# Attention's probability-times-value product: the closing key tile of each query chunk, with its buffers, semaphore counts and waits

A Trainium2 kernel in raw Bass, reviewed for correctness before it was run.

## The reference

~~~python
import numpy as np
import jax
import jax.numpy as jnp
def _softmax(x, axis=-1):
    return jax.nn.softmax(x, axis=axis)
def _gelu(x):
    return jax.nn.gelu(x, approximate=True)
def _silu(x):
    return jax.nn.silu(x)
def _sigmoid(x):
    return jax.nn.sigmoid(x)
def _layernorm(x, axis=-1, eps=1e-05):
    m = jnp.mean(x, axis=axis, keepdims=True)
    v = jnp.var(x, axis=axis, keepdims=True)
    return (x - m) / jnp.sqrt(v + eps)
def _scatter_add(tgt, idx, src, axis=0):
    return tgt.at[idx].add(src)
def _segment_sum(src, seg, n):
    return jax.ops.segment_sum(src, seg, n)
kernel_name = 'mk_adaln_d1_jaxref_r8_361d2b'
def setup_inputs(seed: int=0):
    np.random.seed(seed)
    _w = jnp.asarray
    def _L0_attn_setup():
        import jax, jax.numpy as jnp
        import numpy as np
        import math
        B, T, E = (2, 256, 256)
        G, QPG, D = (4, 4, 128)
        def sinusoidal_pe(t, d, dtype):
            pos = jnp.arange(t, dtype=jnp.float32)[:, None]
            i = jnp.arange(0, d, 2, dtype=jnp.float32)
            inv_freq = jnp.exp(-(jnp.log(10000.0) * i / d))
            ang = pos * inv_freq
            pe = jnp.zeros((t, d), dtype=jnp.float32)
            pe = pe.at[:, 0::2].set(jnp.sin(ang)).at[:, 1::2].set(jnp.cos(ang))
            return pe.astype(dtype)
        key = jax.random.key(seed)
        ks = jax.random.split(key, 6)
        s = lambda fan_in: 1.0 / math.sqrt(fan_in)
        return {'x': jax.random.normal(ks[0], (B, T, E), dtype=jnp.float32), 'wq': jax.random.uniform(ks[1], (E, G * QPG * D), jnp.float32, -s(E), s(E)), 'bq': jax.random.uniform(ks[2], (G * QPG * D,), jnp.float32, -s(E), s(E)), 'wkv': jax.random.uniform(ks[3], (E, 2 * G * D), jnp.float32, -s(E), s(E)), 'bkv': jax.random.uniform(ks[4], (2 * G * D,), jnp.float32, -s(E), s(E)), 'wo': jax.random.uniform(ks[5], (G * QPG * D, E), jnp.float32, -s(G * QPG * D), s(G * QPG * D))}
    _L0_attn_in = _L0_attn_setup()
    def _L0_ffn_setup():
        import jax, jax.numpy as jnp
        import numpy as np
        NUM_EXPERTS_PER_TOK = 2
        key = jax.random.key(seed)
        k1, k2, k3, k4 = jax.random.split(key, 4)
        B, S, D, O, E = (4, 256, 256, 256, 8)
        x = jax.random.normal(k1, (B, S, D), dtype=jnp.float32)
        gate_w = jax.random.normal(k2, (E, D), dtype=jnp.float32) * (1.0 / np.sqrt(D))
        expert_w = jax.random.normal(k3, (E, O, D), dtype=jnp.float32) * (1.0 / np.sqrt(D))
        expert_b = jax.random.normal(k4, (E, O), dtype=jnp.float32) * 0.01
        return {'x': x, 'gate_w': gate_w, 'expert_w': expert_w, 'expert_b': expert_b}
    _L0_ffn_in = _L0_ffn_setup()
    _L0_c = _w((lambda *s: np.random.randn(*s).astype(np.float32) * 0.05)(2, 256))
    _L0_wmod = _w((lambda *s: np.random.randn(*s).astype(np.float32) * 0.05)(256, 6 * 256) * 256 ** (-0.5))
    _d = {'L0_attn_x': _L0_attn_in['x'], 'L0_attn_wq': _L0_attn_in['wq'], 'L0_attn_bq': _L0_attn_in['bq'], 'L0_attn_wkv': _L0_attn_in['wkv'], 'L0_attn_bkv': _L0_attn_in['bkv'], 'L0_attn_wo': _L0_attn_in['wo'], 'L0_ffn_gate_w': _L0_ffn_in['gate_w'], 'L0_ffn_expert_w': _L0_ffn_in['expert_w'], 'L0_ffn_expert_b': _L0_ffn_in['expert_b'], 'L0_c': _L0_c, 'L0_wmod': _L0_wmod}
    _x0 = _d['L0_attn_x']
    _d['L0_attn_x'] = jax.random.normal(jax.random.fold_in(jax.random.key(seed), 1), (2, 1024, 256), dtype=_x0.dtype)
    del _x0
    return _d
def reference(L0_attn_x, L0_attn_wq, L0_attn_bq, L0_attn_wkv, L0_attn_bkv, L0_attn_wo, L0_ffn_gate_w, L0_ffn_expert_w, L0_ffn_expert_b, L0_c, L0_wmod):
    def _L0_attn_ref(x, wq, bq, wkv, bkv, wo):
        import jax, jax.numpy as jnp
        import numpy as np
        import math
        B, T, E = (2, 256, 256)
        G, QPG, D = (4, 4, 128)
        def sinusoidal_pe(t, d, dtype):
            pos = jnp.arange(t, dtype=jnp.float32)[:, None]
            i = jnp.arange(0, d, 2, dtype=jnp.float32)
            inv_freq = jnp.exp(-(jnp.log(10000.0) * i / d))
            ang = pos * inv_freq
            pe = jnp.zeros((t, d), dtype=jnp.float32)
            pe = pe.at[:, 0::2].set(jnp.sin(ang)).at[:, 1::2].set(jnp.cos(ang))
            return pe.astype(dtype)
        b, t, e = x.shape
        q = (x @ wq + bq).reshape(b, t, G, QPG, D).transpose(0, 2, 3, 1, 4)
        kv = (x @ wkv + bkv).reshape(b, t, G, 1, 2 * D).transpose(0, 2, 3, 1, 4)
        k, v = (kv[..., :D], kv[..., D:])
        pe = sinusoidal_pe(t, D, x.dtype)
        q = q + pe
        k = k + pe
        scores = jnp.einsum('bgqtd,bgksd->bgqts', q, k) / math.sqrt(D)
        causal = jnp.tril(jnp.ones((t, t), dtype=bool))
        scores = jnp.where(causal, scores, -jnp.inf)
        probs = jax.nn.softmax(scores, axis=-1)
        out = jnp.einsum('bgqts,bgksd->btgqd', probs, v).reshape(b, t, G * QPG * D)
        return out @ wo
    def _L0_ffn_ref(x, gate_w, expert_w, expert_b):
        import jax, jax.numpy as jnp
        import numpy as np
        NUM_EXPERTS_PER_TOK = 2
        B, S, D = x.shape
        xf = x.reshape(B * S, D)
        gate_logits = xf @ gate_w.T
        top_vals, top_idx = jax.lax.top_k(gate_logits, NUM_EXPERTS_PER_TOK)
        w = jax.nn.softmax(top_vals.astype(jnp.float32), axis=-1).astype(x.dtype)
        y_all = jnp.einsum('td,eod->teo', xf, expert_w) + expert_b[None, :, :]
        y_sel = jnp.take_along_axis(y_all, top_idx[:, :, None], axis=1)
        out = jnp.sum(y_sel * w[:, :, None], axis=1)
        return out.reshape(B, S, -1)
    x = L0_attn_x
    mod = (_silu(L0_c) @ L0_wmod).reshape(L0_c.shape[0], 6, 1, -1)
    sa, ca, ga, sb, cb, gb = (mod[:, 0], mod[:, 1], mod[:, 2], mod[:, 3], mod[:, 4], mod[:, 5])
    ga = (2 * (ga >= 0) - 1) * jnp.maximum(jnp.abs(ga), 0.25)
    gb = (2 * (gb >= 0) - 1) * jnp.maximum(jnp.abs(gb), 0.25)
    h = _layernorm(x, axis=-1) * (1 + ca) + sa
    x = x + ga * _L0_attn_ref(h, L0_attn_wq, L0_attn_bq, L0_attn_wkv, L0_attn_bkv, L0_attn_wo)
    h = _layernorm(x, axis=-1) * (1 + cb) + sb
    x = x + gb * _L0_ffn_ref(h, L0_ffn_gate_w, L0_ffn_expert_w, L0_ffn_expert_b)
    return x
_drawn_inputs = setup_inputs
def setup_inputs(seed=0):
    import zlib
    import numpy as np
    out = dict(_drawn_inputs(seed))
    spreads = {}
    factors = {'L0_attn_wq': 6.173,
     'L0_attn_bq': 8.0,
     'L0_attn_wkv': 3.393,
     'L0_attn_bkv': 5.693,
     'L0_attn_wo': 3.031,
     'L0_ffn_expert_b': 38.134}
    for name, (base, spread) in spreads.items():
        noise = np.random.default_rng([zlib.crc32(name.encode()), seed]).standard_normal(out[name].shape)
        drawn = base * np.exp(spread * noise) if base else spread * noise
        out[name] = jnp.asarray(drawn.astype(out[name].dtype))
    for name, factor in factors.items():
        out[name] = (out[name] * factor).astype(out[name].dtype)
    return out
~~~

## The kernel before

This version passed the check below.

Parts that the change does not touch are left out, as marked.

~~~python
from contextlib import ExitStack
import numpy as np
import concourse.bass as bass
from concourse import mybir
F32 = mybir.dt.float32
F32R = mybir.dt.float32r
U32 = mybir.dt.uint32
ALU = mybir.AluOpType
ACT = mybir.ActivationFunctionType
AXIS_X = mybir.AxisListType.X
P = 128
B, T, E = 2, 1024, 256
G, QPG, D = 4, 4, 128
HEADS = G * QPG
KE = E // P
NT = T // P
CH = 512
NC = T // CH
TPC = CH // P
EXPERTS, O = 8, 256
EPS = 1e-5
SCALE = float(1.0 / np.sqrt(np.float32(D)))
MASKED = -3.0e38
FREE = 2
MIX = [0, 2, 1, 3, 4, 5, 6, 7]
BANK_READ = [max(MIX.index(2 * i), MIX.index(2 * i + 1)) + 1 for i in range(EXPERTS // 2)]
SA, CA, GA, SB, CB, GB = range(6)
STEPS = [(c, j) for c in range(NC) for j in range((c + 1) * TPC)]
NS = len(STEPS)
PT = 3
LAG = 2
LAST_STEP = [max(q for q in range(NS) if STEPS[q][0] == c) for c in range(NC)]
KEYS_POOL = 4
SECOND_HIDDEN = [2, 5, 6, 7]
FIRST_KEYS = 3
SECOND_MODULATION = [1, 2, 6, 7]
FIRST_TURN = 2
PIECES = []
for _i in range(NT):
    _w = (_i + 1) * P
    if _w <= CH:
        PIECES.append((_i, 0, max(_w, 2 * P), True))
    else:
        _a = CH if _w - CH >= 2 * P else _w - 2 * P
        PIECES += [(_i, 0, _a, False), (_i, _a, _w - _a, True)]
assert len(PIECES) == NS
FIRST_PIECE = [next(q for q in range(NS) if PIECES[q][0] == i) for i in range(NT)]
def score_offset(i):
    w = (i + 1) * P
    return CH - PIECES[FIRST_PIECE[i]][2] if w > CH else 0
def prob_offset(i):
    return P * i * (i + 1) // 2
PROBS = prob_offset(NT)
def position_table():
    f = np.float32
    pos = np.arange(T, dtype=f)[:, None]
    i = np.arange(0, D, 2, dtype=f)
    inv_freq = np.exp(-(np.log(f(10000.0)) * i / f(D))).astype(f)
    ang = (pos * inv_freq).astype(f)
    pe = np.zeros((T, D), f)
    pe[:, 0::2] = np.sin(ang)
    pe[:, 1::2] = np.cos(ang)
    return np.ascontiguousarray(pe.T)
def adaln_block(nc, x, wq, bq, wkv, bkv, wo, gate_w, expert_w, expert_b, c_in, wmod, out):
    ctx = ExitStack()
    with ctx:
        def sem(name):
            return ctx.enter_context(nc.semaphore(name))
        top = [-(-nc.sbuf_base // 64) * 64]
        def at(name, shape, dt, offset):
            return nc.alloc_sbuf_tensor_at(name, shape, dt, offset=offset)
        def sb(name, shape, dt=F32):
            size = int(np.prod(shape[1:])) * 4
            offset = top[0]
            top[0] = -(-(offset + size) // 32) * 32
            assert top[0] <= nc.sbuf_usable_end, (name, top[0], nc.sbuf_usable_end)
            return at(name, shape, dt, offset)
        def here():
            return top[0]
        h_at = here()
        h_hi = sb("h_hi", [P, KE, B * T], F32R)
        h_lo = sb("h_lo", [P, KE, B * T], F32R)
        kv_at = here()
        k_hi = sb("k_hi", [P, G, T], F32R)
        k_lo = sb("k_lo", [P, G, T], F32R)
        v_hi = sb("v_hi", [P, NT, G, D], F32R)
        v_lo = sb("v_lo", [P, NT, G, D], F32R)
        acc_at = here()
        acc = sb("acc", [P, B * NT, E])
        p_at = here()
        probs = [sb(f"probs{i}", [P, PROBS]) for i in range(2)]
        pt_hi = sb("pt_hi", [P, PT, CH], F32R)
        pt_lo = sb("pt_lo", [P, PT, CH], F32R)
        pz_hi = sb("pz_hi", [P, 2 * P], F32R)
        pz_lo = sb("pz_lo", [P, 2 * P], F32R)
        q_at = here()
        q_hi, q_lo = zip(*[(sb(f"q_hi{i}", [P, T], F32R), sb(f"q_lo{i}", [P, T], F32R)) for i in range(2)])
        raw = sb("raw", [P, 2, CH])
        o_at = here()
        o_hi, o_lo = zip(*[(sb(f"o_hi{c}", [P, CH], F32R), sb(f"o_lo{c}", [P, CH], F32R)) for c in range(NC)])
        wq_raw = sb("wq_raw", [P, KE, D])
        wq_at = here()
        wq_hi = [sb(f"wq_hi{i}", [P, KE, D], F32R) for i in range(2)]
        wq_lo = [sb(f"wq_lo{i}", [P, KE, D], F32R) for i in range(2)]
        wo_raw = sb("wo_raw", [P, E])
        wo_hi = [sb(f"wo_hi{i}", [P, E], F32R) for i in range(2)]
        wo_lo = [sb(f"wo_lo{i}", [P, E], F32R) for i in range(2)]
        pos = sb("pos", [P, T])
        v_bias = sb("v_bias", [P, CH])
        ident = sb("ident", [P, P])
# ... lines 111 to 181 left out
        ps_s = ctx.enter_context(nc.psum_tensor("ps_s", [P, 2, T], F32))
        ps_t = ctx.enter_context(nc.psum_tensor("ps_t", [P, 2, CH], F32))
        ps_o = ctx.enter_context(nc.psum_tensor("ps_o", [P, CH], F32))
        ps_m = ctx.enter_context(nc.psum_tensor("ps_m", [P, CH], F32))
        def kv_bank(u):
            return ps_s[:, (u % 4) // 2, (u % 2) * CH:(u % 2 + 1) * CH]
        def raw_of(u):
            return raw[:, u % 2, :]
        x_in = [sem(f"x_in{i}") for i in range(NC + B - 1)]
# ... lines 191 to 239 left out
        def _(sp):
# ... lines 241 to 285 left out
            for i in range(2):
                sp.sem_inc(out_done[i], 16)
            with sp.Fori(0, B * NT // 2 - 1) as it:
                for par in range(2):
# ... lines 290 to 292 left out
            for i in range(2):
                sp.wait_ge(out_done[i], 16 * (B * NT // 2 + 1))
        @block.gpsimd
        def _(pool):
            pool.memset(ident[:, :], 0.0).then_inc(pool_step, 1)
            pool.memset(mask[:, :], 0.0).then_inc(pool_step, 1)
            pool.wait_ge(pool_step, 2)
            pool.affine_select(out=ident[:, :], in_=ident[:, :], compare_op=ALU.not_equal, fill=1.0, base=0,
                               pattern=[[-1, P]], channel_multiplier=1).then_inc(const_set, 1)
            pool.affine_select(out=mask[:, :], in_=mask[:, :], compare_op=ALU.is_ge, fill=MASKED, base=0,
                               pattern=[[-1, P]], channel_multiplier=1).then_inc(const_set, 1)
            pool.memset(ones_row[:, :], 1.0).then_inc(const_set, 1)
            pool.memset(neg_half[:, :], -0.5).then_inc(const_set, 1)
            pool.iota(iota8[:, :], pattern=[[1, EXPERTS]], base=0, channel_multiplier=0,
                      allow_small_or_imprecise_dtypes=True).then_inc(const_set, 1)
            for z in (pz_hi, pz_lo):
                pool.memset(z[:, :].bitcast(F32), 0.0).then_inc(const_set, 1)
            pool.wait_ge(const_set, 4)
            def inverse_deviations(lo, hi, count):
                pool.wait_ge(var_set, count)
                pool.tensor_tensor(rstd[:, lo:hi], var_eps[:, lo:hi], neg_half[:, lo:hi],
                                   ALU.pow).then_inc(rstd_set, 1)
            for c in range(NC):
                inverse_deviations(c * TPC, (c + 1) * TPC, c + 1)
            def cut_wkv(b):
                for i, (hi, lo) in enumerate(((wk_hi, wk_lo), (wv_hi, wv_lo))):
                    for k in range(KE):
                        pool.wait_ge(wkv_hi_set, 4 * b + 2 * i + k + 1)
                        pool.tensor_tensor(lo[:, k, :, :], wkv_raw[:, k, :, i, :], hi[:, k, :, :].bitcast(F32),
                                           ALU.subtract).then_inc(wkv_lo_set, 1)
            def clear_sums(b):
                pool.wait_ge(ht_mm[b], NC * KE)
                pool.memset(acc[:, b * NT:(b + 1) * NT, :], 0.0).then_inc(acc_zero, 1)
            def keys_lo():
                for u in range(KEYS_POOL):
                    c, g = divmod(u, G)
                    part = slice(c * CH, (c + 1) * CH)
                    pool.wait_ge(kv_hi, u + 1)
                    pool.tensor_tensor(k_lo[:, g, part], raw_of(u), k_hi[:, g, part].bitcast(F32),
                                       ALU.subtract).then_inc(k_cut, 1)
                pool.wait_ge(xn_set, NT)
                inverse_deviations(0, NT, NC + 1)
            def values_lo(b):
                for j in range(NT):
                    pool.wait_ge(kv_hi, 16 * b + G * NC + j + 1)
                    pool.tensor_tensor(v_lo[:, j, :, :].rearrange("p g d -> p (g d)"), raw_of(G * NC + j),
                                       v_hi[:, j, :, :].rearrange("p g d -> p (g d)").bitcast(F32),
                                       ALU.subtract).then_inc(v_cut, 1)
            def second_hidden_lo():
                for u in range(NC * KE):
                    c, k = divmod(u, KE)
                    part = slice(T + c * CH, T + (c + 1) * CH)
                    pool.wait_ge(ht_hi[1], u + 1)
                    pool.tensor_tensor(h_lo[:, k, part], h1_raw[:, u % 2, :], h_hi[:, k, part].bitcast(F32),
                                       ALU.subtract).then_inc(ht_lo[1], 1)
            def cut_wq(n, par):
                pool.wait_ge(wq_in, (n + 1) * 16)
                if not (isinstance(n, int) and n < 2):
                    pool.wait_ge(q_mm, n * NC - 2)
                pool.sem_inc(seen_pool, 1)
                pool.tensor_scalar(wq_hi[par][:, :, :], wq_raw[:, :, :], 1.0, 1.0, ALU.mult,
                                   ALU.mult).then_inc(wq_hi_set, 1)
                pool.wait_ge(wq_hi_set, n + 1)
                pool.tensor_tensor(wq_lo[par][:, :, :], wq_raw[:, :, :], wq_hi[par][:, :, :].bitcast(F32),
                                   ALU.subtract).then_inc(wq_cut, 1)
            def cut_wo(n, par):
                pool.wait_ge(wo_in, (n + 1) * 16)
                if not (isinstance(n, int) and n < 2):
                    pool.wait_ge(y_mm, n * 4 - 4)
                pool.sem_inc(seen_pool, 1)
                pool.tensor_scalar(wo_hi[par][:, :], wo_raw[:, :], 1.0, 1.0, ALU.mult,
                                   ALU.mult).then_inc(wo_hi_set, 1)
                pool.wait_ge(wo_hi_set, n + 1)
                pool.tensor_tensor(wo_lo[par][:, :], wo_raw[:, :], wo_hi[par][:, :].bitcast(F32),
                                   ALU.subtract).then_inc(wo_cut, 1)
            def queries_lo(n, par, c):
                part = slice(c * CH, (c + 1) * CH)
                pool.wait_ge(q_hi_set, n * NC + (c + 1))
                pool.tensor_tensor(q_lo[par][:, part], raw[:, c, :], q_hi[par][:, part].bitcast(F32),
                                   ALU.subtract).then_inc(q_lo_set, 1)
            def frame(n, l):
                par = l % 2
# ... lines 375 to 412 left out
            def hidden_lo(n, par):
                pool.wait_ge(h2_hi_set, n + 1)
                pool.tensor_tensor(h2_lo[par][:, :, :], h2[:, par, :, :], h2_hi[par][:, :, :].bitcast(F32),
                                   ALU.subtract).then_inc(h2_lo_set, 1)
            def finish(n, b, par, use):
                pool.wait_ge(out_done[par], use * 16 + 16)
# ... lines 419 to 460 left out
        def _(pe):
            def product(out_ap, a, b, start, stop):
                nc.tensor.matmul(out_ap, a[1], b[0], start=start, stop=False)
                nc.tensor.matmul(out_ap, a[0], b[1], start=False, stop=False)
                return nc.tensor.matmul(out_ap, a[0], b[0], start=False, stop=stop)
            pe.wait_ge(const_set, 4)
            pe.wait_ge(c_in_set, 16)
            nb = HEADS + G
# ... lines 469 to 482 left out
            def turn_normalised(u):
                c, k = divmod(u, KE)
                pe.wait_ge(xn_set, TPC * (c + 1))
                if u >= 2:
                    pe.wait_ge(ht_raw[0], u - 1)
# ... lines 488 to 491 left out
            def turn_second(u):
                c, k = divmod(u, KE)
                pe.wait_ge(xn1_set, TPC * (c + 1))
                if u == 0:
                    pe.wait_ge(q_raw, 4)
# ... lines 497 to 510 left out
            for k in range(KE):
                last = pe.transpose(ps_o[:, 64 + EXPERTS * k:64 + EXPERTS * (k + 1)],
                                    gate_rows[:, k * P:(k + 1) * P], ident[0:EXPERTS, 0:EXPERTS])
            last.then_inc(rows_t, 1)
            pe.matmul(ps_m[:, :], ones_row[0:1, :], vb_row[0:1, :], start=True, stop=True).then_inc(vb_mm, 1)
            def queries(n, par, b, c, bank=ps_m):
                pe.wait_ge(wq_cut, n + 1)
                tokens = slice(b * T + c * CH, b * T + (c + 1) * CH)
                for k in range(KE):
                    last = product(bank[:, :], (wq_hi[par][:, k, :], wq_lo[par][:, k, :]),
                                   (h_hi[:, k, tokens], h_lo[:, k, tokens]), k == 0, k == KE - 1)
                last.then_inc(q_mm, 1)
            def score_piece(n, par, g, q, first):
                i, c0, w, ends = PIECES[q]
                if i % TPC == 0 and q == FIRST_PIECE[i]:
                    pe.wait_ge(q_lo_set, n * NC + (i // TPC + 1))
                if q == FIRST_PIECE[i] and not (first and i < 2):
                    pe.wait_ge(exp_set, n * NT + (i - 1))
                rows = slice(i * P, (i + 1) * P)
                col = score_offset(i) + c0
                keys = slice(c0, c0 + w)
                last = product(ps_s[:, i % 2, col:col + w], (q_hi[par][:, rows], q_lo[par][:, rows]),
                               (k_hi[:, g, keys], k_lo[:, g, keys]), True, True)
                if ends:
                    last.then_inc(s_mm, 1)
            def turn_probs(n, par, q, first):
                c, j = STEPS[q]
                if j == 0:
                    pe.wait_ge(exp_set, n * NT + (c + 1) * TPC)
                if not (first and q < 2):
                    pe.wait_ge(pt_lo_set, n * NS + (q - 1))
                for i in range(max(j, c * TPC), (c + 1) * TPC):
                    p0 = prob_offset(i) + j * P
                    col = (i - c * TPC) * P
                    last = pe.transpose(ps_t[:, q % 2, col:col + P], probs[par][:, p0:p0 + P], ident[:, :])
                last.then_inc(t_mm, 1)
            def weigh_values(n, g, q, first):
                c, j = STEPS[q]
                pe.wait_ge(pt_lo_set, n * NS + (q + 1))
                if j == 0 and not (first and c == 0):
                    pe.wait_ge(o_lo_set, n * NC + c)
                v = (v_hi[:, j, g, :], v_lo[:, j, g, :])
                if q in LAST_STEP:
                    last = product(ps_o[:, CH - 2 * P:CH], v, (pz_hi[:, :], pz_lo[:, :]), False, True)
                else:
                    lo = (max(j, c * TPC) - c * TPC) * P
                    last = product(ps_o[:, lo:CH], v, (pt_hi[:, q % PT, lo:CH], pt_lo[:, q % PT, lo:CH]),
                                   j == 0, False)
                last.then_inc(pv_mm, 1)
            def project(n, par, c, pair):
                if pair == 0:
                    pe.wait_ge(o_lo_set, n * NC + (c + 1))
                    if c == 0:
                        pe.wait_ge(wo_cut, n + 1)
                for i in range(2):
                    rows = slice((2 * pair + i) * P, (2 * pair + i + 1) * P)
                    last = product(ps_m[:, i * E:(i + 1) * E], (o_hi[c][:, rows], o_lo[c][:, rows]),
                                   (wo_hi[par][:, :], wo_lo[par][:, :]), True, True)
                last.then_inc(y_mm, 1)
            def turn_weights(u):
                e2, k = divmod(u, KE)
                if u == 0:
                    pe.wait_ge(we_in, 16)
# ... lines 574 to 590 left out
            def turn_hidden(n, par, bank=None):
# ... lines 592 to 596 left out
                last.then_inc(h2_t, 1)
            def gate(n, par, bank=ps_o):
                pe.wait_ge(h2_set, n * KE + KE)
                if not (isinstance(n, int) and n < 2):
# ... lines 601 to 670 left out
            def keys(b, u):
# ... lines 672 to 678 left out
                if u >= 4:
                    pe.wait_ge(kv_raw, 16 * b + u - 3)
                tokens = slice(b * T + c * CH, b * T + (c + 1) * CH)
                for k in range(KE):
                    last = product(kv_bank(u), (wk_hi[:, k, g, :], wk_lo[:, k, g, :]),
                                   (h_hi[:, k, tokens], h_lo[:, k, tokens]), k == 0, k == KE - 1)
                last.then_inc(kv_mm, 1)
            def values(b, j):
                if j == 0:
                    pe.wait_ge(wkv_lo_set, 4 * (b + 1))
                if j >= 2:
                    pe.wait_ge(kv_raw, 16 * b + G * NC + j - 1)
                elif b == 0:
                    pe.wait_ge(ht_raw[0], NC * KE)
                else:
                    pe.wait_ge(pt_lo_set, NS * b * HEADS)
                s = b * T + j * P
                for k in range(KE):
                    w = [t[:, k, :, :].rearrange("p g d -> p (g d)") for t in (wv_hi, wv_lo)]
                    last = product(ps_t[:, j % 2, :], (h_hi[:, k, s:s + P], h_lo[:, k, s:s + P]), w,
                                   k == 0, k == KE - 1)
                last.then_inc(kv_mm, 1)
            for b in range(B):
                n0 = b * HEADS
                if b == 0:
                    for u in range(G * NC):
                        keys(0, u)
                        if u == G * NC // 2:
                            pe.wait_ge(vb_set, 1)
                            modulate(1)
                    pe.wait_ge(modt_set, 2)
                else:
                    for q in range(NS - LAG, NS):
                        weigh_values(n0 - 1, G - 1, q, False)
                    pe.wait_ge(y_add, n0 * 4 - 2)
                queries(n0, 0, b, 0)
                values(b, 0)
                if b > 0:
                    pe.wait_ge(o_lo_set, n0 * NC)
                queries(n0, 0, b, 1, ps_o)
                pe.wait_ge(q_raw, n0 * NC + 1)
                if b > 0:
# ... lines 721 to 727 left out
                for q in range(NS):
# ... lines 729 to 732 left out
                    if PIECES[q][3] and i == 5:
                        if b > 0:
                            pe.wait_ge(y_add, n0 * 4)
                        queries(n0 + 1, 1, b, 0)
                pe.wait_ge(v_cut, NT * (b + 1))
                pe.wait_ge(q_raw, n0 * NC + 2)
                frame(n0, 0, b)
# ... lines 740 to 748 left out
            def mix_bias(n, par):
                pe.wait_ge(coef_t_set, n + 1)
                pe.matmul(ps_m[:, 0:O], coef_t[:, par, :], ebias[:, :], start=True, stop=True).then_inc(yb_mm, 1)
            def experts(n, par, e2):
                if e2 == 0:
# ... lines 754 to 795 left out
        def _(act):
            def keep_hi(dst, src, scale=1.0):
                return nc.scalar.activation(dst, src, ACT.Copy, scale=scale)
            act.dma_start(wmod_sb[:, :, 0:2 * E].rearrange("p k (m e) -> p k m e", e=E),
# ... lines 800 to 807 left out
            def cut_weights(b, i, halves=range(KE)):
                act.wait_ge(wkv_in, 16 * (b + 1))
                for k in halves:
                    keep_hi((wk_hi, wv_hi)[i][:, k, :, :], wkv_raw[:, k, :, i, :]).then_inc(wkv_hi_set, 1)
            def hidden(b, u):
                c, k = divmod(u, KE)
# ... lines 814 to 820 left out
                act.wait_ge(ht_raw[b], u + 1)
                keep_hi(h_hi[:, k, b * T + c * CH:b * T + (c + 1) * CH], mid).then_inc(ht_hi[b], 1)
            def normalise_second(first_tile):
                act.wait_ge(shift_set, 1)
# ... lines 825 to 831 left out
                hidden(0, u)
            cut_weights(0, 1)
            def exponentials(n, par, i):
                w = (i + 1) * P
                act.wait_ge(max_set, n * NT + (i + 1))
                col = score_offset(i)
                nc.scalar.activation(probs[par][:, prob_offset(i):prob_offset(i) + w], ps_s[:, i % 2, col:col + w],
                                     ACT.Exp, bias=neg_max[:, par, i:i + 1],
                                     accum_out=sums[:, par, i:i + 1]).then_inc(exp_set, 1)
            def probs_hi(n, q, first):
                c, j = STEPS[q]
                act.wait_ge(t_mm, n * NS + (q + 1))
                if not (first and q < PT):
                    act.wait_ge(pv_mm, n * NS + (q - PT + 1))
                lo = (max(j, c * TPC) - c * TPC) * P
                dst = pz_hi[:, P:2 * P] if q in LAST_STEP else pt_hi[:, q % PT, lo:CH]
                keep_hi(dst, ps_t[:, q % 2, lo:CH]).then_inc(pt_hi_set, 1)
            def output_hi(n, c, first):
                act.wait_ge(pv_mm, n * NS + (LAST_STEP[c] + 1))
                if not first:
                    act.wait_ge(y_mm, n * 4 + (2 * c - 2))
                keep_hi(o_hi[c][:, :], ps_o[:, :]).then_inc(o_hi_set, 1)
            def queries_hi(n, par, c):
                act.wait_ge(q_raw, n * NC + (c + 1))
                keep_hi(q_hi[par][:, c * CH:(c + 1) * CH], raw[:, c, :]).then_inc(q_hi_set, 1)
            def frame(n, l, b):
                par = l % 2
                prev, nxt, nxt2 = l > 0, l + 1 < HEADS, l + 2 < HEADS
                first = isinstance(n, int) and n == 0
                turning = b + 1 < B and l + 1 == HEADS
                for q in range(NS):
                    if turning and q == 0:
                        act.wait_ge(t_mm, n * NS)
                        cut_weights(1, 0, (0,))
                    if q == 1 and prev:
                        output_hi(n - 1, 1, isinstance(n, int) and n == 1)
                    probs_hi(n, q, first)
                    if q == LAST_STEP[0] + LAG:
                        output_hi(n, 0, first)
                    if q == (1 if turning else 0):
                        if turning:
                            cut_weights(1, 0, (1,))
# ... lines 874 to 882 left out
                    if b + 1 == B and l + 1 == HEADS:
                        if FIRST_TURN <= q < FIRST_TURN + EXPERTS // 2 * KE:
                            weights_hi(q - FIRST_TURN)
                        if q == 10:
                            hidden2(0, 0, 0, kv_bank(1))
                    if first and q in SECOND_HIDDEN:
                        hidden(1, SECOND_HIDDEN.index(q))
                    if first and q + 1 == NS:
                        act.wait_ge(ht_lo[1], NC * KE)
                    if turning:
                        if q == 2:
                            cut_weights(1, 1)
                        if FIRST_KEYS < q <= FIRST_KEYS + G * NC:
                            upper(1, q - FIRST_KEYS - 1)
            def upper(b, u):
                act.wait_ge(kv_raw, 16 * b + u + 1)
                if u < G * NC:
                    c, g = divmod(u, G)
                    scale = SCALE
                    if b == 0 and u < KEYS_POOL:
                        keep_hi(raw_of(u), raw_of(u), SCALE).then_inc(k_scaled, 1)
                        act.wait_ge(k_scaled, u + 1)
                        scale = 1.0
                    keep_hi(k_hi[:, g, c * CH:(c + 1) * CH], raw_of(u), scale).then_inc(kv_hi, 1)
                else:
                    keep_hi(v_hi[:, u - G * NC, :, :].rearrange("p g d -> p (g d)"), raw_of(u)).then_inc(kv_hi, 1)
            def hidden2(n, b, par, bank=None):
                if bank is None:
                    bank = ps_t[:, par, :]
                act.wait_ge(h2_t, n + 1)
                for k in range(KE):
                    nc.scalar.activation(h2[:, par, k, :], bank[:, k * P:(k + 1) * P], ACT.Identity,
                                         scale=modt[:, 3, k, b:b + 1], bias=modt[:, 2, k, b:b + 1]).then_inc(h2_set, 1)
                act.wait_ge(h2_set, n * KE + KE)
                act.wait_ge(moe_mm, (n + 1) * 4)
                keep_hi(h2_hi[par][:, :, :], h2[:, par, :, :]).then_inc(h2_hi_set, 1)
            def read_logits(n, par, bank=ps_o):
                act.wait_ge(gate_mm, n + 1)
                nc.scalar.activation(logits[:, par, :], bank[:, 0:EXPERTS], ACT.Copy).then_inc(logits_set, 1)
            def gap_exponential(n, par):
                act.wait_ge(gap_set, n + 1)
# ... lines 924 to 930 left out
            def weights_hi(u):
                e2, k = divmod(u, KE)
                act.wait_ge(we_t, u + 1)
                keep_hi(we_hi[:, k, 2 * e2:2 * e2 + 2, :].rearrange("p x o -> p (x o)"),
                        kv_bank(2 + u % 2)).then_inc(we_hi_set, 1)
            for b in range(B):
# ... lines 937 to 990 left out
        def _(dve):
# ... lines 992 to 999 left out
            nc.vector.tensor_tensor(flat_c, flat_c, sig_tmp[:, 2, :], ALU.mult).then_inc(silu_set, 1)
            def row_stats(b, lo, hi):
                for i in range(lo, hi):
                    nc.vector.bn_stats(stats[:, i, :], xs[:, b * NT + i, :]).then_inc(ln_step, 1)
            def deviations(b, lo, hi):
                for i in range(lo, hi):
                    dve.wait_ge(ln_step, b * NT + i + 1)
                    nc.vector.bn_aggr(mv[:, i, :], stats[:, i, :]).then_inc(agg_step, 1)
                dve.wait_ge(agg_step, b * NT + hi)
                nc.vector.tensor_scalar(var_eps[:, lo:hi], mv[:, lo:hi, 1], EPS, None, ALU.add).then_inc(var_set, 1)
            def modulation_columns(pair):
                dve.wait_ge(modt_mm, pair + 1)
# ... lines 1012 to 1020 left out
            for c in range(NC):
                dve.wait_ge(rstd_set, c + 1)
                for i in range(c * TPC, (c + 1) * TPC):
                    nc.vector.tensor_scalar(xs[:, i, :], xs[:, i, :], mv[:, i, 0:1], rstd[:, i:i + 1],
                                            ALU.subtract, ALU.mult).then_inc(xn_set, 1)
                if c == 0:
                    modulation_columns(0)
            for u in range(NC * KE):
# ... lines 1029 to 1031 left out
                nc.vector.tensor_tensor(h_lo[:, k, part], raw[:, u % 2, :], h_hi[:, k, part].bitcast(F32),
                                        ALU.subtract).then_inc(ht_lo[0], 1)
            dve.wait_ge(rows_t, 1)
            nc.vector.tensor_copy(qk_bias[:, :], ps_o[:, 0:HEADS + G])
# ... lines 1036 to 1039 left out
            def kv_raw_part(b, u):
# ... lines 1041 to 1044 left out
                elif u >= G * NC + NC:
                    dve.wait_ge(v_cut, NT * b + u - G * NC - 1)
                elif b == 0:
                    dve.wait_ge(ht_lo[0], NC * KE)
# ... lines 1049 to 1051 left out
                if u < G * NC:
                    c, g = divmod(u, G)
                    last = nc.vector.scalar_tensor_tensor(raw_of(u), kv_bank(u),
                                                          qk_bias[:, HEADS + g:HEADS + g + 1],
                                                          pos[:, c * CH:(c + 1) * CH], ALU.add, ALU.add)
                else:
                    last = nc.vector.tensor_tensor(raw_of(u), ps_t[:, u % 2, :], v_bias[:, :], ALU.add)
                last.then_inc(kv_raw, 1)
            def second_shift():
# ... lines 1061 to 1063 left out
            def keys_lo(b, u):
                c, g = divmod(u, G)
                part = slice(c * CH, (c + 1) * CH)
                if b == 0 and u == KEYS_POOL:
                    dve.wait_ge(k_cut, KEYS_POOL)
                dve.wait_ge(kv_hi, 16 * b + u + 1)
                nc.vector.scalar_tensor_tensor(k_lo[:, g, part], raw_of(u), SCALE, k_hi[:, g, part].bitcast(F32),
                                               ALU.mult, ALU.subtract).then_inc(k_cut, 1)
            def mask_tile(n, i):
                col = score_offset(i) + i * P
                own = ps_s[:, i % 2, col:col + P]
                dve.wait_ge(s_mm, n * NT + (i + 1))
                nc.vector.tensor_tensor(own, own, mask[:, :], ALU.add).then_inc(masked, 1)
            def maxima(n, par, i):
                w = (i + 1) * P
                col = score_offset(i)
                dve.wait_ge(masked, n * NT + (i + 1))
                nc.vector.tensor_reduce(neg_max[:, par, i:i + 1], ps_s[:, i % 2, col:col + w], AXIS_X, ALU.max,
                                        negate=True).then_inc(max_set, 1)
            def probs_lo(n, q):
                c, j = STEPS[q]
                dve.wait_ge(pt_hi_set, n * NS + (q + 1))
                lo = (max(j, c * TPC) - c * TPC) * P
                hi_t, lo_t = [(z[:, P:2 * P] if q in LAST_STEP else t[:, q % PT, lo:CH])
                              for z, t in ((pz_hi, pt_hi), (pz_lo, pt_lo))]
                nc.vector.tensor_tensor(lo_t, ps_t[:, q % 2, lo:CH], hi_t.bitcast(F32),
                                        ALU.subtract).then_inc(pt_lo_set, 1)
            def output_lo(n, c):
                dve.wait_ge(o_hi_set, n * NC + (c + 1))
                nc.vector.tensor_tensor(o_lo[c][:, :], ps_o[:, :], o_hi[c][:, :].bitcast(F32),
                                        ALU.subtract).then_inc(o_lo_set, 1)
            def queries_raw(n, g, b, c, r, after=None, bank=ps_m):
                head = r + g * QPG
                bias = qk_bias[:, head:head + 1] if isinstance(head, int) else qk_bias[:, bass.ds(head, 1)]
                if after:
                    dve.wait_ge(*after)
                else:
                    dve.wait_ge(q_lo_set, n * NC + (c - 1))
                dve.wait_ge(q_mm, n * NC + (c + 1))
                nc.vector.scalar_tensor_tensor(raw[:, c, :], bank[:, :], bias, pos[:, c * CH:(c + 1) * CH],
                                               ALU.add, ALU.add).then_inc(q_raw, 1)
            def queries_lo(n, par, c):
                part = slice(c * CH, (c + 1) * CH)
                dve.wait_ge(q_hi_set, n * NC + (c + 1))
                nc.vector.tensor_tensor(q_lo[par][:, part], raw[:, c, :], q_hi[par][:, part].bitcast(F32),
                                        ALU.subtract).then_inc(q_lo_set, 1)
            def sum_inverse(n, par, c):
                part = slice(c * TPC, (c + 1) * TPC)
                dve.wait_ge(exp_set, n * NT + (c + 1) * TPC)
                nc.vector.reciprocal(rsum[:, par, part], sums[:, par, part]).then_inc(rsum_set, 1)
            def add_projection(n, par, b, c, pair):
# ... lines 1115 to 1117 left out
                for i in range(2):
                    tile = c * TPC + 2 * pair + i
                    row = acc[:, b * NT + tile, :]
                    last = nc.vector.scalar_tensor_tensor(row, ps_m[:, i * E:(i + 1) * E],
# ... lines 1122 to 1197 left out
            def weights_lo(u):
                e2, k = divmod(u, KE)
                dve.wait_ge(we_hi_set, u + 1)
                hi, lo = [t[:, k, 2 * e2:2 * e2 + 2, :].rearrange("p x o -> p (x o)") for t in (we_hi, we_lo)]
                nc.vector.tensor_tensor(lo, kv_bank(2 + u % 2), hi.bitcast(F32), ALU.subtract).then_inc(we_lo_set, 1)
            def modulation_part(b, i):
                g = (ps_m[:, :], kv_bank(0))[b]
# ... lines 1205 to 1210 left out
                elif i == 1:
                    nc.vector.tensor_scalar(size, g, -1.0, 0.25, ALU.mult, ALU.max).then_inc(gmod_step, 1)
                elif i == 2:
                    dve.wait_ge(gmod_step, 3 * b + 2)
                    nc.vector.tensor_tensor(size, g, size, ALU.max).then_inc(gmod_step, 1)
                else:
                    dve.wait_ge(gmod_step, 3 * b + 3)
# ... lines 1218 to 1231 left out
            def normalise(n, par):
# ... lines 1233 to 1235 left out
                nc.vector.tensor_scalar(xn2[:, par, :], row(n), mv2[:, par, 0:1], rs2[:, par, :],
                                        ALU.subtract, ALU.mult).then_inc(xn2_set, 1)
            for b in range(B):
                n0 = b * HEADS
# ... lines 1240 to 1288 left out
            def choose(n, par):
                dve.wait_ge(logits_set, n + 1)
                dve.sem_inc(seen, 1)
                nc.vector.max(top_v[:, par, :], logits[:, par, :]).then_inc(gate_step, 1)
                dve.wait_ge(gate_step, n * 7 + 1)
                nc.vector.tensor_scalar(gap[:, par, :], top_v[:, par, 1:2], top_v[:, par, 0:1], None,
                                        ALU.subtract).then_inc(gap_set, 1)
                nc.vector.max_index(top_i[:, par, :], top_v[:, par, :], logits[:, par, :]).then_inc(gate_step, 1)
                dve.wait_ge(gate_step, n * 7 + 2)
# ... lines 1298 to 1354 left out
_INS = ['L0_attn_x', 'L0_attn_wq', 'L0_attn_bq', 'L0_attn_wkv', 'L0_attn_bkv', 'L0_attn_wo', 'L0_ffn_gate_w',
        'L0_ffn_expert_w', 'L0_ffn_expert_b', 'L0_c', 'L0_wmod']
_OUTS = [((B, T, E), 'float32')]
def kernel(**inputs):
# ... lines 1359 to 1364 left out
    for name in _INS:
        a = _np.ascontiguousarray(inputs[name])
        arrays[f"in_{name}_dram"] = a
        args.append(nc.dram_tensor(f"in_{name}_dram", a.shape, _mybir.dt.from_np(a.dtype), kind="ExternalInput").ap())
    for i, (shape, dtype) in enumerate(_OUTS):
        dt = _mybir.dt.from_np(_np.dtype(dtype))
        args.append(nc.dram_tensor(f"out_{i}_dram", shape, dt, kind="ExternalOutput").ap())
# ... lines 1372 to 1375 left out
~~~

## The change

The closing key tile of each query chunk touches only 128 output columns. Its three split float32r products, padded to 256 columns with zeros, are replaced by one plain float32 matmul of 128 columns. Unsplit copies of the two value tiles (`v_whole`) and of the transposed probabilities (`pt_whole`) feed that matmul, so the zero padding, the vector-engine cut for those steps and the eighth split value tile all go away. `pt_lo_set` now counts ten cuts per head (`CUTS`) instead of twelve, and waits that concern a closing step move to `pt_hi_set`.

~~~diff
--- before.py
+++ after.py
@@ -29,8 +29,9 @@
 NS = len(STEPS)
 PT = 3
 LAG = 2
 LAST_STEP = [max(q for q in range(NS) if STEPS[q][0] == c) for c in range(NC)]
+CUTS = NS - NC
 KEYS_POOL = 4
 SECOND_HIDDEN = [2, 5, 6, 7]
 FIRST_KEYS = 3
 SECOND_MODULATION = [1, 2, 6, 7]
@@ -50,8 +51,10 @@
     return CH - PIECES[FIRST_PIECE[i]][2] if w > CH else 0
 def prob_offset(i):
     return P * i * (i + 1) // 2
 PROBS = prob_offset(NT)
+def cuts_before(q):
+    return q - sum(s < q for s in LAST_STEP)
 def position_table():
     f = np.float32
     pos = np.arange(T, dtype=f)[:, None]
     i = np.arange(0, D, 2, dtype=f)
@@ -82,18 +85,18 @@
         h_lo = sb("h_lo", [P, KE, B * T], F32R)
         kv_at = here()
         k_hi = sb("k_hi", [P, G, T], F32R)
         k_lo = sb("k_lo", [P, G, T], F32R)
-        v_hi = sb("v_hi", [P, NT, G, D], F32R)
-        v_lo = sb("v_lo", [P, NT, G, D], F32R)
+        v_hi = sb("v_hi", [P, NT - 1, G, D], F32R)
+        v_lo = sb("v_lo", [P, NT - 1, G, D], F32R)
+        v_whole = sb("v_whole", [P, NC, G, D])
         acc_at = here()
         acc = sb("acc", [P, B * NT, E])
         p_at = here()
         probs = [sb(f"probs{i}", [P, PROBS]) for i in range(2)]
         pt_hi = sb("pt_hi", [P, PT, CH], F32R)
         pt_lo = sb("pt_lo", [P, PT, CH], F32R)
-        pz_hi = sb("pz_hi", [P, 2 * P], F32R)
-        pz_lo = sb("pz_lo", [P, 2 * P], F32R)
+        pt_whole = sb("pt_whole", [P, P])
         q_at = here()
         q_hi, q_lo = zip(*[(sb(f"q_hi{i}", [P, T], F32R), sb(f"q_lo{i}", [P, T], F32R)) for i in range(2)])
         raw = sb("raw", [P, 2, CH])
         o_at = here()
@@ -304,10 +307,8 @@
             pool.memset(ones_row[:, :], 1.0).then_inc(const_set, 1)
             pool.memset(neg_half[:, :], -0.5).then_inc(const_set, 1)
             pool.iota(iota8[:, :], pattern=[[1, EXPERTS]], base=0, channel_multiplier=0,
                       allow_small_or_imprecise_dtypes=True).then_inc(const_set, 1)
-            for z in (pz_hi, pz_lo):
-                pool.memset(z[:, :].bitcast(F32), 0.0).then_inc(const_set, 1)
             pool.wait_ge(const_set, 4)
             def inverse_deviations(lo, hi, count):
                 pool.wait_ge(var_set, count)
                 pool.tensor_tensor(rstd[:, lo:hi], var_eps[:, lo:hi], neg_half[:, lo:hi],
@@ -334,8 +335,11 @@
                 inverse_deviations(0, NT, NC + 1)
             def values_lo(b):
                 for j in range(NT):
                     pool.wait_ge(kv_hi, 16 * b + G * NC + j + 1)
+                    if j + 1 == NT:
+                        pool.sem_inc(v_cut, 1)
+                        continue
                     pool.tensor_tensor(v_lo[:, j, :, :].rearrange("p g d -> p (g d)"), raw_of(G * NC + j),
                                        v_hi[:, j, :, :].rearrange("p g d -> p (g d)").bitcast(F32),
                                        ALU.subtract).then_inc(v_cut, 1)
             def second_hidden_lo():
@@ -536,27 +540,30 @@
             def turn_probs(n, par, q, first):
                 c, j = STEPS[q]
                 if j == 0:
                     pe.wait_ge(exp_set, n * NT + (c + 1) * TPC)
-                if not (first and q < 2):
-                    pe.wait_ge(pt_lo_set, n * NS + (q - 1))
+                if (q - 2) % NS in LAST_STEP and not (first and q < 2):
+                    pe.wait_ge(pt_hi_set, n * NS + (q - 1))
+                elif not (first and q < 2):
+                    pe.wait_ge(pt_lo_set, n * CUTS + cuts_before(max(q - 1, 0)))
                 for i in range(max(j, c * TPC), (c + 1) * TPC):
                     p0 = prob_offset(i) + j * P
                     col = (i - c * TPC) * P
                     last = pe.transpose(ps_t[:, q % 2, col:col + P], probs[par][:, p0:p0 + P], ident[:, :])
                 last.then_inc(t_mm, 1)
             def weigh_values(n, g, q, first):
                 c, j = STEPS[q]
-                pe.wait_ge(pt_lo_set, n * NS + (q + 1))
                 if j == 0 and not (first and c == 0):
                     pe.wait_ge(o_lo_set, n * NC + c)
-                v = (v_hi[:, j, g, :], v_lo[:, j, g, :])
                 if q in LAST_STEP:
-                    last = product(ps_o[:, CH - 2 * P:CH], v, (pz_hi[:, :], pz_lo[:, :]), False, True)
+                    pe.wait_ge(pt_hi_set, n * NS + (q + 1))
+                    last = nc.tensor.matmul(ps_o[:, CH - P:CH], v_whole[:, c, g, :], pt_whole[:, :],
+                                            start=False, stop=True)
                 else:
+                    pe.wait_ge(pt_lo_set, n * CUTS + cuts_before(q + 1))
                     lo = (max(j, c * TPC) - c * TPC) * P
-                    last = product(ps_o[:, lo:CH], v, (pt_hi[:, q % PT, lo:CH], pt_lo[:, q % PT, lo:CH]),
-                                   j == 0, False)
+                    last = product(ps_o[:, lo:CH], (v_hi[:, j, g, :], v_lo[:, j, g, :]),
+                                   (pt_hi[:, q % PT, lo:CH], pt_lo[:, q % PT, lo:CH]), j == 0, False)
                 last.then_inc(pv_mm, 1)
             def project(n, par, c, pair):
                 if pair == 0:
                     pe.wait_ge(o_lo_set, n * NC + (c + 1))
@@ -690,9 +697,10 @@
                     pe.wait_ge(kv_raw, 16 * b + G * NC + j - 1)
                 elif b == 0:
                     pe.wait_ge(ht_raw[0], NC * KE)
                 else:
-                    pe.wait_ge(pt_lo_set, NS * b * HEADS)
+                    pe.wait_ge(pt_lo_set, CUTS * b * HEADS)
+                    pe.wait_ge(pt_hi_set, NS * b * HEADS)
                 s = b * T + j * P
                 for k in range(KE):
                     w = [t[:, k, :, :].rearrange("p g d -> p (g d)") for t in (wv_hi, wv_lo)]
                     last = product(ps_t[:, j % 2, :], (h_hi[:, k, s:s + P], h_lo[:, k, s:s + P]), w,
@@ -843,9 +851,9 @@
                 act.wait_ge(t_mm, n * NS + (q + 1))
                 if not (first and q < PT):
                     act.wait_ge(pv_mm, n * NS + (q - PT + 1))
                 lo = (max(j, c * TPC) - c * TPC) * P
-                dst = pz_hi[:, P:2 * P] if q in LAST_STEP else pt_hi[:, q % PT, lo:CH]
+                dst = pt_whole[:, :] if q in LAST_STEP else pt_hi[:, q % PT, lo:CH]
                 keep_hi(dst, ps_t[:, q % 2, lo:CH]).then_inc(pt_hi_set, 1)
             def output_hi(n, c, first):
                 act.wait_ge(pv_mm, n * NS + (LAST_STEP[c] + 1))
                 if not first:
@@ -904,9 +912,14 @@
                         act.wait_ge(k_scaled, u + 1)
                         scale = 1.0
                     keep_hi(k_hi[:, g, c * CH:(c + 1) * CH], raw_of(u), scale).then_inc(kv_hi, 1)
                 else:
-                    keep_hi(v_hi[:, u - G * NC, :, :].rearrange("p g d -> p (g d)"), raw_of(u)).then_inc(kv_hi, 1)
+                    j = u - G * NC
+                    if j + 1 < NT:
+                        last = keep_hi(v_hi[:, j, :, :].rearrange("p g d -> p (g d)"), raw_of(u))
+                    if j % TPC + 1 == TPC:
+                        last = keep_hi(v_whole[:, j // TPC, :, :].rearrange("p g d -> p (g d)"), raw_of(u))
+                    last.then_inc(kv_hi, 1)
             def hidden2(n, b, par, bank=None):
                 if bank is None:
                     bank = ps_t[:, par, :]
                 act.wait_ge(h2_t, n + 1)
@@ -1081,14 +1094,14 @@
                 nc.vector.tensor_reduce(neg_max[:, par, i:i + 1], ps_s[:, i % 2, col:col + w], AXIS_X, ALU.max,
                                         negate=True).then_inc(max_set, 1)
             def probs_lo(n, q):
                 c, j = STEPS[q]
+                if q in LAST_STEP:
+                    return
                 dve.wait_ge(pt_hi_set, n * NS + (q + 1))
                 lo = (max(j, c * TPC) - c * TPC) * P
-                hi_t, lo_t = [(z[:, P:2 * P] if q in LAST_STEP else t[:, q % PT, lo:CH])
-                              for z, t in ((pz_hi, pt_hi), (pz_lo, pt_lo))]
-                nc.vector.tensor_tensor(lo_t, ps_t[:, q % 2, lo:CH], hi_t.bitcast(F32),
-                                        ALU.subtract).then_inc(pt_lo_set, 1)
+                nc.vector.tensor_tensor(pt_lo[:, q % PT, lo:CH], ps_t[:, q % 2, lo:CH],
+                                        pt_hi[:, q % PT, lo:CH].bitcast(F32), ALU.subtract).then_inc(pt_lo_set, 1)
             def output_lo(n, c):
                 dve.wait_ge(o_hi_set, n * NC + (c + 1))
                 nc.vector.tensor_tensor(o_lo[c][:, :], ps_o[:, :], o_hi[c][:, :].bitcast(F32),
                                         ALU.subtract).then_inc(o_lo_set, 1)
~~~

## The check

The check is the build for the chip, then a run in the instruction-level simulator with its race detector on. The run must end, and the outputs must be finite and agree with the reference within bounds. The ways it can end:

A. it passes
B. a data race: two accesses to the same memory (SBUF, PSUM or DRAM) that nothing orders, a PSUM bank conflict among them
C. a semaphore race: a wait that different increments can meet, or an increment or clear that is not ordered with a wait and can change what the wait sees
D. deadlock or hang: instructions wait on each other for ever, whether the build finds the cycle, the simulator stops, or the run times out
E. NaN or inf turns up in an output or on the way
F. wrong values: finite, but they differ from the reference by more than the check allows
G. a read of memory that was never written or still holds another tile's data, or an access out of bounds
H. the build refuses the kernel: no space, an operand or instruction that the hardware rules do not allow, or a check of the builder such as low-precision accumulation
I. the chip stops the program with an error

## The review, before the run

**Constants.** `NS` is 12 and `LAST_STEP` is [3, 11], at (c, j) = (0, 3) and (1, 7). `CUTS` is 10. `cuts_before` gives 3 at q=3, 3 at q=4, 10 at q=11 and 10 at q=12.

**`ps_t` reuse in `turn_probs`.** Step q overwrites the bank of step q-2.
- q=0: the previous step 10 is a cut, and the wait is `n*10`, which covers it.
- q=1: the previous step 11 is closing, and the wait is `pt_hi_set >= n*12`. ACT is now its only reader.
- q=2, 3, 4: the waits are 1, 2 and 3 cuts, covering steps 0, 1 and 2.
- q=5: the wait is `pt_hi_set >= n*12+4`, covering step 3.
- q=6: the wait is 4 cuts (0, 1, 2, 4). q=11 waits for 9, which includes step 9.

Each wait is equal to or weaker than the old one, so none adds a cycle. `values(1, 0)` and `values(1, 1)` wait on both semaphores with 160 and 192, the full totals of batch 0.

**`weigh_values`.** Cut steps wait for `cuts_before(q+1)`, which includes step q. DVE waited on `pt_hi_set` before cutting, so `pt_hi` is covered too. Closing steps wait for `pt_hi_set >= n*12+q+1`, the increment on the `pt_whole` copy.

**`pt_whole`, one buffer.** ACT at q=11 waits `pv_mm >= n*12+9`, past step 3. At q=3 of the next head it waits `n*12+1`, past the previous step 11. Head 0 at q=3 also waits, because `q < PT` is false.

**`v_whole` and `v_hi`.** Tile 3 is written to both, since chunk 1 still needs it split. Tile 7 goes only to `v_whole`. Cut steps use j up to 6, within `NT - 1` entries. For tile 3, `kv_hi` rides on the second ACT copy. Copies on that queue finish in order, as the code already assumes with `last.then_inc` elsewhere. Batch 1 overwrites only after `kv_raw`, which follows PE's last `weigh_values` of batch 0.

**`v_cut`, the place that deserves the least trust.** For j=7 the pool runs `pool.sem_inc(v_cut, 1)`. The Trainium skill's PSUM page warns that an increment executed by the sequencer does not signal completion of earlier engine work. It can therefore fire while the subtraction for j=6 is in flight.
- PE waits for `NT * (b + 1)`, which needs all eight increments. It thus covers `v_lo[6]` and, through the pool's wait on `kv_hi`, `v_whole`.
- DVE's `kv_raw_part` waits run from 1 to 6 (plus 8 in batch 1). The bare increment depends on `kv_raw` for u=15, which follows the wait for 6, so it cannot meet any of them.
- Only a wait for exactly seven, placed after u=15, would be ambiguous. The candidate is the `after` of `queries_raw(n0 + 1, ...)` on `raw[:, 0]`, which is not shown. If it waits for eight, or comes before u=15, it is safe.

**`const_set`.** Its total falls from 7 to 5. The visible waits ask for 4. The old zero tiles could reach PE through later pool semaphores, so nothing visible needed 7.

**Lost transitivity.** PE no longer learns DVE's progress at steps 3 and 11. Adjacent cut steps still wait on DVE, and the visible uses of `ps_m`, `ps_o` and `ps_s` have their own waits.

**Memory.** The value region is unchanged: 2×14336+4096 = 32768 bytes. The probability region shrinks by 1536 bytes, and later offsets follow `here()`. An overlay reaching past `q_at` would be affected, but nothing shown suggests one.

**PSUM and numerics.** j=0 starts the group over all 512 columns, so the closing matmul with `start=False` accumulates on set written-bits. Both operands are F32, and float32 matmuls already occur in `mix_bias` and the bias broadcast. Shapes are [128,128] by [128,128] into 128 columns. A Copy from F32 to F32 loses nothing, so precision is no worse than the split product.

**Uninitialised reads.** `pt_whole` and both `v_whole` tiles are fully written before use.

Chances: A 0.64, B 0.09, C 0.13, D 0.05, E 0.01, F 0.03, G 0.01, H 0.03, I 0.01.

Forecast: A

## The result

The version passed the check.

## An earlier try

An earlier version of this change failed with a data race:

~~~text
PsumBankConflict: PSUM bank conflict (core 0): PE WRITE(ps_t) and the earlier Activation READ(ps_t) both use PSUM bank 4, partitions 0-31, and nothing orders them: the earlier instruction is Activation instruction #85 and engine PE is only synchronized with Activation instructions through #84. Two engines may not access one 2048-byte PSUM bank within the same 32-partition quadrant at the same time, reads included and whether or not their bytes overlap (here partitions 0-127 on Activation and 0-127 on PE): the bank is one single-ported RAM per partition and the hardware does not arbitrate. On trn2 the NEFF runs to completion and NRT reports TRAINIUM_NC_ERROR_TYPE_PSUM_COLLISION (NRT_EXEC_COMPLETED_WITH_ERR, code 1004), a colliding read can return corrupted data and a colliding Activation or DVE write is mostly dropped; measured for every pairing of a PE write, an Activation read or write and a DVE read or write in one block, clean across quadrants and across banks. Order the two with a semaphore wait, or put them on different banks. (neuron-cc's scheduler fences such pairs, in a pass concourse does not run; Tile serializes the accesses to each PSUM bank.)
[cut]
~~~

From that version to this one:

~~~diff
--- before.py
+++ after.py
@@ -538,19 +538,19 @@
                 if ends:
                     last.then_inc(s_mm, 1)
             def turn_probs(n, par, q, first):
                 c, j = STEPS[q]
                 if j == 0:
                     pe.wait_ge(exp_set, n * NT + (c + 1) * TPC)
                 if (q - 2) % NS in LAST_STEP and not (first and q < 2):
                     pe.wait_ge(pt_hi_set, n * NS + (q - 1))
                 elif not (first and q < 2):
-                    pe.wait_ge(pt_lo_set, n * CUTS + cuts_before(q - 1))
+                    pe.wait_ge(pt_lo_set, n * CUTS + cuts_before(max(q - 1, 0)))
                 for i in range(max(j, c * TPC), (c + 1) * TPC):
                     p0 = prob_offset(i) + j * P
                     col = (i - c * TPC) * P
                     last = pe.transpose(ps_t[:, q % 2, col:col + P], probs[par][:, p0:p0 + P], ident[:, :])
                 last.then_inc(t_mm, 1)
             def weigh_values(n, g, q, first):
                 c, j = STEPS[q]
                 if j == 0 and not (first and c == 0):
                     pe.wait_ge(o_lo_set, n * NC + c)
~~~

## Why

The change gives one semaphore a new stride. `pt_lo_set` rises by 10 per head instead of 12, because steps 3 and 11 are no longer cut. Every wait on it has to be renumbered, and waits about those two steps have to move to `pt_hi_set`.

**`turn_probs` at q = 0: the earlier try decides this place.** Step q writes `ps_t[:, q % 2, ...]`, which step q-2 used last. For q = 0 of a head that follows another in its batch, that is step 10 of the head before.
- `(0 - 2) % 12` is 10, which is not in `LAST_STEP`, so the `elif` branch runs.
- The earlier version asked for `cuts_before(q - 1)`. `cuts_before(-1)` is -1 - 0 = -1, so PE waited for `n * 10 - 1`.
- The ten cuts of a head belong to steps 0, 1, 2, 4, 5, 6, 7, 8, 9 and 10. All but the last end with step 9, so PE could overwrite the bank while step 10 was still being read.
- The tool reported a PE write to `ps_t` against an earlier Activation read in the same bank. PE was synchronized through Activation instruction #84, and the read was #85.

For every q ≥ 1, `max(q - 1, 0)` equals `q - 1`. The fix therefore changes only the value at q = 0, now `n * CUTS + 0`, which includes step 10. That #85 is step 10's `keep_hi` is inferred from the arithmetic and not named by the tool.

The old formula `n * NS + (q - 1)` was right at q = 0. There the -1 stood for step 11, which really was an increment. In the new numbering step 11 has no increment, so the -1 removes step 10's instead.

**`turn_probs` at q = 1 and q = 5.** Here the previous step on the bank is a closing step, with ACT as its only reader (at q = 1 of batch 1's first head, `values` has used the bank since). The waits are `pt_hi_set` at `n * 12 + 0` and `n * 12 + 4`. A count of cuts at q = 5 would be `cuts_before(4)` = 3, which says nothing about step 3's copy. That form was not run.

**`pt_whole`.** There is one buffer for both closing steps. ACT waits for `pv_mm` at `n * NS + (q - PT + 1)`: `n * 12 + 9` at q = 11, past step 3, and `n * 12 + 1` at q = 3, past the previous head's step 11. PE reads it only after `pt_hi_set` reaches `n * NS + (q + 1)`.

**`v_cut`.** The bare `pool.sem_inc(v_cut, 1)` keeps the total at eight per batch, so `pe.wait_ge(v_cut, NT * (b + 1))` can still be met. It stands behind the wait on `kv_hi` for the last value tile, so it also follows ACT's read of that raw buffer. The visible DVE waits in `kv_raw_part` need only counts 1 to 6 within a batch, and each is passed before the bare increment can occur. Dropping the increment would leave PE waiting for an eighth count; that was not run.

**Accumulation.** The j = 0 product starts the group over columns 0 to 511 of `ps_o`. The closing matmul with `start=False` therefore adds to written columns.

**Not settled.** Further consumers of `v_cut`, `const_set` and `raw` may stand in lines left out. The pass shows no fault there but does not show which line orders them. No run removed any one of the other waits, so only the q = 0 wait is shown to be needed.

## On a chip

The first copy of value tile 3, into `v_hi`, carries no increment and is covered by the later `v_whole` copy's, so on silicon this relies on ScalarE finishing the two in order; the Trainium skill's PSUM page calls that queue strict FIFO, and no chip run is shown. The tool message says a bank collision on trn2 lets the program run to completion and report code 1004, so an unordered pair of accesses to one bank that the simulator did not see could appear there as an error status, wrong data or both.

## The review in hindsight

The forecast of A was right. The deciding step was the trip-by-trip trace of `turn_probs`, which began with q = 0: "the previous step 10 is a cut, and the wait is `n*10`, which covers it". That is the value the earlier try got wrong by one.

Weaknesses remain. The review did not say that `n*10` depends on `max(q - 1, 0)`, and that `cuts_before(-1)` would be -1. It gave its least trust to `v_cut` and more chance to C than to B, while the hazard that the earlier try demonstrated was the bank reuse.

The support for the two-copy increment on tile 3 was also thin. It cites `last.then_inc` "elsewhere", but the printed uses before the change are on PE and DVE; the visible ACT copies each carry their own increment. The conclusion held in the run.

## What to carry to other kernels

When a change removes some increments from a semaphore that spans loop trips, recompute every wait on it, beginning with the first trips, whose predecessor lies in the previous round. A helper that counts events before index q should be evaluated at negative arguments, because a -1 that once meant "all but the final step" can come to drop a step that is still needed. For each reused PSUM bank, name its last reader or writer on every other engine and check that a wait covers that access. Where the reader whose increment a wait counted has been removed, check that the wait now covers every user that remains.
